# A change to a kernel

A Trainium2 kernel in raw Bass. Each change is traced through the code before it is run; then its result is given, and at the end why.

## The inputs

From the reference program:

~~~python
kernel_name = 'mk_adj_preln_d4_adj_r2_d3ea9e'
~~~

The reference program's inputs, by name, type and shape:

~~~text
x: float32 [8, 1024, 256]
adj: float32 [8, 1024, 1024]
L0_gnn_Wq_w: float32 [256, 256]
L0_gnn_Wq_b: float32 [256]
L0_gnn_Wk_w: float32 [256, 256]
L0_gnn_Wk_b: float32 [256]
L0_gnn_Wv_w: float32 [256, 256]
L0_gnn_Wv_b: float32 [256]
L1_gnn_w: float32 [256, 256]
L2_gnn_W: float32 [256, 512]
L3_gnn_Wv: float32 [256, 256]
L3_gnn_bv: float32 [256]
L3_gnn_aw: float32 [512, 1]
L3_gnn_ab: float32 [1]
L3_gnn_Wk: float32 [3, 256, 256]
L3_gnn_bk: float32 [3, 256]
~~~

## The kernel

This version passes the check below. Parts that the changes do not touch are left out, as marked.

~~~python
from contextlib import ExitStack
import concourse.bass as bass
from concourse import mybir
F32 = mybir.dt.float32
F32R = mybir.dt.float32r
ALU = mybir.AluOpType
ACT = mybir.ActivationFunctionType
P = 128
B, N, D = 8, 1024, 256
NB = N // P
FB = D // P
CH = 512
BPC = CH // P
NT = NB * (N // CH)
NV = NT // 2
RW = D + 2
ACCS = 4
S_BANK = 4
HRING = 3
R3_RING = 3
RING = 3
LN_EPS, DEG_EPS, SUM_EPS = 1e-5, 1e-6, 1e-12
LNS = 4 * NB
RES = 5 * NB
ENDS = {0: BPC, BPC: BPC + 1, BPC + 1: NB}
DEN = NB + len(ENDS)
RDEN = 2 * len(ENDS) + 1
L0, L1, L2, L3A, L3B = (NB * k for k in range(5))
BLOCKS_PE = "O4 T0 O5 T1 J0 O6 T2 J1 T3 J2 O7 T4 J3 T5 J4 F0 T6 J5 F1 T7 J6 F2 J7 F3 F4 F5 F6 F7"
BLOCKS_ACT = "N0 H0 N1 N2 H1 R0 N3 H2 R1 N4 H3 R2 N5 H4 R3 N6 H5 R4 H6 R5 N7 H7 R6 R7"
BLOCKS_DVE = ("X0 S0 X1 S1 X2 S2 H0 X3 S3 H1 X4 S4 R0 H2 R1 X5 S5 H3 X6 S6 R2 H4 R3 X7 S7 H5 R4 H6 R5 "
              "H7 R6 R7 Q0")
WEIGHTS_PE = ("O4 T0 O5 T1 J0 O6 T2 J1 I0 T3 J2 T4 I1 O7 J3 I2 T5 I3 G0 J4 G1 T6 J5 I4 T7 J6 G2 I5 J7 "
              "G3 I6 G4 I7 G5 V0 G6 V1 V2 V3 G7 V4 V5 V6 V7")
WEIGHTS_ACT = ("N0 H0 N1 N2 H1 R0 N3 H2 R1 N4 H3 R2 N5 H4 R3 N6 C0 N7 H5 G0 R4 H6 E0 H7 G1 R5 R6 E1 W0 "
               "G2 R7 E2 C1 W1 G3 E3 G4 W2 E4 G5 W3 E5 W4 E6 G6 W5 E7 W6 G7 W7 K0 K1 K2 K3")
WEIGHTS_DVE = ("X0 S0 X1 S1 X2 S2 H0 X3 S3 H1 X4 S4 R0 H2 R1 X5 S5 H3 X6 S6 R2 H4 X7 S7 R3 L0 H5 R4 H6 "
               "L1 H7 P0 R5 R6 L2 P1 R7 W0 L3 P2 W1 L4 P3 W2 L5 P4 W3 L6 P5 W4 L7 D0 Y0 Y1 Y2 Y3 P6 W5 "
               "P7 W6 W7")
WEIGHTS_POOL = "N0 N1 N2 N3 N4 N5 N6 N7 S0 S1 S2 S3 S4 K4 K5 K6 K7 S5 S6 S7 B0 B1"
TAIL_PE = "E0 E1 T4 E2 T5 E3 J4 T6 J5 T7 F4 J6 F5 J7 F6 F7"
TAIL_ACT = "N4 N5 H4 N6 H5 N7 R4 H6 R5 H7 R6 R7"
TAIL_DVE = "X4 S4 X5 X6 S5 X7 S6 S7 H4 H5 R4 H6 R5 H7 R6 R7"
FIRST_ACT = "N0 N1 N2 H0 H1 N3 H2 N4 H3 N5 H4 N6 H5 N7 H6 H7"
LAST_PE = "T0 T1 E0 E1 E2 T2 E3 T3 F4 T4 F5 T5 F6 T6 F7 T7 O4 t0 t1 O5 t2 O6 t3 O7"
LAST_ACT = "N0 N1 N2 H0 H1 K4 K5 K6 K7 N3 H2 N4 H3 N5 H4 N6 H5 N7 H6 H7 t0 t1 t2 t3"
LAST_DVE = ("S0 S1 S2 K0 K1 K2 K3 S3 S4 D4 Y4 D5 Y5 H0 Y6 Y7 H1 S5 H2 S6 H3 S7 H4 H5 H6 X0 H7 X1 X2 "
            "X3 X4 t0 t1 X5 t2 X6 t3 X7")
def gnn_program(nc, x_d, adjT_d, Wq_d, Wk_d, bq_d, bk_d, WvT_d, bv_d, w1_d, w2_d,
                wv3T_d, bv3_d, aw_d, ab_d, wk2_d, wk10_d, bk3_d, out_d):
    ctx = ExitStack()
    with ctx:
        def sb(name, shape, dt=F32):
            return ctx.enter_context(nc.sbuf_tensor(name, shape, dt))
        def sem(name):
            return ctx.enter_context(nc.semaphore(name))
        KB = 1024
        base = -(-nc.sbuf_base // 32) * 32
        sb("slab", [P, 108 * KB // 4])
        def at(name, shape, dt, off):
            return nc.alloc_sbuf_tensor_at(name, shape, dt, offset=base + off)
        a_hi = at("a_hi", [P, NB, N], F32R, 0)
        a_lo = at("a_lo", [P, NB, N], F32R, 32 * KB)
        a_work = at("a_work", [P, NB, N], F32, 32 * KB)
        t_hi = at("t_hi", [P, FB, N], F32R, 64 * KB)
        t_lo = at("t_lo", [P, FB, N], F32R, 72 * KB)
# ... lines 67 to 75 left out
        wq_raw = at("wq_raw", [P, FB, D], F32, 0)
        wk_raw = at("wk_raw", [P, FB, D], F32, 2 * KB)
        wv_raw = at("wv_raw", [P, FB, D], F32, 32 * KB)
        w1_raw = at("w1_raw", [P, FB, D], F32, 34 * KB)
        wv3_raw = at("wv3_raw", [P, FB, D], F32, 8 * KB)
        wk2_raw = at("wk2_raw", [P, FB, D], F32, 36 * KB)
        w2_raw = at("w2_raw", [P, FB, 2 * D], F32, 38 * KB)
        wk10_raw = at("wk10_raw", [P, FB, 2 * D], F32, 42 * KB)
        bk3_raw = at("bk3_raw", [P, 3, D], F32, 46 * KB)
        bq_raw = at("bq_raw", [P, FB], F32, 23 * KB)
        bk_raw = at("bk_raw", [P, FB], F32, 23 * KB + 32)
        bv3_raw = at("bv3_raw", [P, FB], F32, 23 * KB + 64)
        aw_raw = at("aw_raw", [P, 2, FB], F32, 23 * KB + 96)
        ab_raw = at("ab_raw", [P, 1], F32, 23 * KB + 128)
        bb = at("bb", [P, 2, FB], F32, 23 * KB + 160)
        aws = at("aws", [P, FB], F32, 23 * KB + 192)
        ones = at("ones", [P, P], F32, 24 * KB)
        sums = at("sums", [P, 2], F32, 25 * KB)
        bk_two = at("bk_two", [P, D], F32, 49 * KB)
        x_in = sb("x_in", [P, NB, D])
        x = sb("x", [P, NB, D])
        r_hi = [sb(f"r{k}_hi", [P, NB, RW], F32R) for k in range(2)]
        r_lo = [sb(f"r{k}_lo", [P, NB, D], F32R) for k in range(2)]
        adj_in = sb("adj_in", [P, 2, 2, CH])
        wm = [sb(f"wm_{s}", [P, FB, D], F32R) for s in ("hi", "lo")]
        wv = [sb(f"wv_{s}", [P, FB, RW], F32R) for s in ("hi", "lo")]
        w1 = [sb(f"w1_{s}", [P, FB, D], F32R) for s in ("hi", "lo")]
        w2 = [sb(f"w2_{s}", [P, FB, 2 * D], F32R) for s in ("hi", "lo")]
        wk2 = [sb(f"wk2_{s}", [P, FB, RW], F32R) for s in ("hi", "lo")]
        wk10 = [sb(f"wk10_{s}", [P, FB, 2 * D], F32R) for s in ("hi", "lo")]
        bv_row = sb("bv_row", [P, D])
# ... lines 107 to 111 left out
        mv = sb("mv", [P, NB, 2])
        ve = sb("ve", [P, NB])
        rstd = sb("rstd", [P, NB])
        nmr = sb("nmr", [P, NB])
        minus_half = sb("minus_half", [P, 1])
        tc = sb("tc", [P, FB])
        g0 = sb("g0", [P, 1])
        s0 = sb("s0", [P, 1])
# ... lines 120 to 123 left out
        esi = sb("esi", [P, NB])
        rden = sb("rden", [P, NB])
        ps = ctx.enter_context(nc.psum_tensor("ps", [P, 8, CH], F32))
        w_loaded, w_more_loaded = sem("w_loaded"), sem("w_more_loaded")
        x_loaded, stored = sem("x_loaded"), sem("stored")
        adj_loaded = [sem("adj_loaded0"), sem("adj_loaded1")]
        setup_v, setup_p, setup_a, setup_pe = sem("setup_v"), sem("setup_p"), sem("setup_a"), sem("setup_pe")
        bn_done, mv_done = sem("bn_done"), sem("mv_done")
        ve_done, rstd_done, nmr_done = sem("ve_done"), sem("rstd_done"), sem("nmr_done")
        xb_done = sem("xb_done")
        h_done, hthi_done = sem("h_done"), sem("hthi_done")
        tr_done = sem("tr_done")
        htlo_done = sem("htlo_done")
# ... lines 137 to 147 left out
        gh_done, g1_done, own_done = sem("gh_done"), sem("g1_done"), sem("own_done")
        ghi_done, glo_done, glo_late_done = sem("ghi_done"), sem("glo_done"), sem("glo_late_done")
        SETUP_BB = 2 + 2 + 1 + 3
        SETUP_T = SETUP_BB + (2 + 1 + 2) * FB
        SETUP_V = SETUP_T + 2 * FB + 4
        SETUP_P = 3 + 5 + 2
        WEIGHTS = ((wv, wv_raw), (w1, w1_raw), (w2, w2_raw), (wk2, wk2_raw), (wk10, wk10_raw))
        R_OF = {L0: 0, L1: 1, L2: 0, L3A: 1, L3B: 0}
        N_W, N_W_MORE = 8, 7
        def tr_bank(l, j):
            return 7 if j % 2 == 0 or (l == 1 and j < BPC) else 5
        def pj_bank(l, j):
            if l == 0:
                return (6, 7)[j % 2]
            return 6 if j % 2 == 0 or (l == 1 and j < BPC) else 4
        def last_use(bank, l, j):
            q = l * NB + j
            return next((p + 1 for p in range(q - 1, -1, -1) if bank(*divmod(p, NB)) == bank(l, j)), 0)
        T_BANKS = (7, 5, 7, 5)
        SI_BANKS = (0, 1)
        GH_BANKS = (2, 3, 7, 6, 5, 4, 7, 6)
        NEXT = 4
        def term(which, j):
            return terms[:, which + j // BPC, j % BPC]
        def bank_of(k):
            return slice(k.start % ACCS, k.start % ACCS + k.stop - k.start)
        def blk(j):
            return slice(j * P, (j + 1) * P)
        def pair(v):
            c, m = v // (NB // 2), v % (NB // 2) * 2
            return slice(m, m + 2), chunk(c)
        def chunk(c):
            return slice(c * CH, (c + 1) * CH)
        block = ctx.enter_context(nc.Block())
        @block.sync
        def _(sp):
            def halves(w):
                return w.rearrange("(a p) n -> p a n", p=P)
            def load_x(i):
                sp.dma_start(x_in[:], x_d[i].rearrange("(j p) d -> p j d", p=P)).then_inc(x_loaded, 16)
            def load_adj(i, s):
                c, pair_of = s % 8 // 4, s % 4
                src = adjT_d[i].rearrange("(a m p) n -> a p m n", m=2, p=P)[pair_of][:, :, chunk(c)]
                sp.dma_start(adj_in[:, s % 2], src).then_inc(adj_loaded[s % 2], 16)
            def freed(i, s):
                if s <= 9:
                    sp.wait_ge(mul_done, i * NT + 2 * (s - 1))
                    sp.wait_ge(alo_done, i * NV + s - 1)
                else:
                    sp.wait_ge(mul3_done, i * NV + s - 9)
            def graph(i, more):
                for s in range(2, 8):
                    freed(i, s)
                    load_adj(i, s)
                sp.wait_ge(res_read, i * RES + L1)
                if more:
                    load_x(i + 1)
                for s in range(8, 16):
                    freed(i, s)
                    load_adj(i, s)
                if more:
                    for s in range(16, 18):
                        freed(i, s)
                        load_adj(i + 1, s - 16)
                for j, end in ((0, 4), (4, 8)) if more else ((0, 4), (4, 6), (6, 7), (7, 8)):
                    store(i, j, end)
            def store(i, j, end):
                sp.wait_ge(out_done, i * NB + end)
                sp.dma_start(out_d[i].rearrange("(j p) d -> p j d", p=P)[:, j:end],
                             x[:, j:end]).then_inc(stored, 16)
            for dst, src in (
                (wk_raw[:], halves(Wk_d)), (wq_raw[:], halves(Wq_d)), (bq_raw[:], bq_d), (bk_raw[:], bk_d),
                (wv3_raw[:], halves(wv3T_d)), (bv3_raw[:], bv3_d), (aw_raw[:], aw_d),
                (ab_raw[:], ab_d.partition_broadcast(P)),
            ):
                sp.dma_start(dst, src).then_inc(w_loaded, 16)
            load_x(0)
            for k, (dst, src) in enumerate((
                (wv_raw[:], halves(WvT_d)), (bv_row[:], bv_d.partition_broadcast(P)),
                (w1_raw[:], halves(w1_d)), (w2_raw[:], halves(w2_d)), (wk2_raw[:], halves(wk2_d)),
                (wk10_raw[:], halves(wk10_d)), (bk3_raw[:], bk3_d.partition_broadcast(P)),
            )):
                sp.dma_start(dst, src).then_inc(w_more_loaded, 16)
                if k == 1:
                    for s in range(2):
                        load_adj(0, s)
            for i in range(B):
                graph(i, i + 1 < B)
            sp.wait_ge(stored, 16 * (1 + 2 * (B - 1) + 4))
        @block.gpsimd
        def _(pool):
            gp = nc.gpsimd
            gp.memset(ident[:], 0.0).then_inc(setup_p, 1)
            gp.memset(minus_half[:], -0.5).then_inc(setup_p, 1)
            pool.wait_ge(setup_p, 2)
            gp.affine_select(out=ident[:], in_=ident[:], compare_op=ALU.not_equal, fill=1.0, base=0,
                             pattern=[[-1, P]], channel_multiplier=1).then_inc(setup_p, 1)
            def rstds(i, l, j):
                q = l * NB + j + 1
                pool.wait_ge(mv_done, i * LNS + q)
                gp.tensor_scalar(ve[:, j:j + 1], mv[:, j, 1:2], LN_EPS, 1.0, ALU.add, ALU.mult).then_inc(ve_done, 1)
                pool.wait_ge(ve_done, i * LNS + q)
                gp.tensor_tensor(rstd[:, j:j + 1], ve[:, j:j + 1], minus_half[:], ALU.pow).then_inc(rstd_done, 1)
                pool.wait_ge(rstd_done, i * LNS + q)
                gp.tensor_scalar(nmr[:, j:j + 1], mv[:, j, 0:1], rstd[:, j:j + 1], -1.0,
                                 ALU.mult, ALU.mult).then_inc(nmr_done, 1)
            def own3(i, c):
                pool.wait_ge(g1_done, i * NB + (c + 1) * BPC)
                gp.tensor_tensor(terms[:, OWN + c], terms[:, OWN + c],
                                 bk_row[:].unsqueeze(1).broadcast_to([P, BPC, D]), ALU.add).then_inc(own_done, 1)
            def split_g(i, j):
                pool.wait_ge(ghi_done, i * NB + j + 1)
                gp.tensor_tensor(r_lo[0][:, j, 0:D], term(G1, j), r_hi[0][:, j, 0:D].bitcast(F32),
                                 ALU.subtract).then_inc(glo_late_done, 1)
            for j in range(NB):
                rstds(0, 0, j)
            steps = [3]
            def link(ins):
                steps[0] += 1
                ins.then_inc(setup_p, 1)
                pool.wait_ge(setup_p, steps[0])
            pool.wait_ge(w_more_loaded, 16 * N_W_MORE)
            for k, ((hi, lo), raw) in enumerate(WEIGHTS):
                width = raw.shape[2]
                pool.wait_ge(setup_a, k + 1)
                link(gp.tensor_tensor(lo[:, :, 0:width], raw[:], hi[:, :, 0:width].bitcast(F32), ALU.subtract))
            link(gp.tensor_tensor(bk_two[:], bk3_raw[:, 0], bk3_raw[:, 1], ALU.add))
            link(gp.tensor_tensor(bk_row[:], bk_two[:], bk3_raw[:, 2], ALU.add))
            assert steps[0] == SETUP_P
            for i in range(B):
                for v in range(NV):
                    for j in range(2 * v, min(2 * v + 2, NB)):
                        pool.wait_ge(h_done, i * LNS + j + 1)
                        gp.tensor_tensor(x_in[:, j], x_in[:, j], bv_row[:], ALU.add).then_inc(xb_done, 1)
                    for j in {4: (0, 1, 2), 5: (3,)}.get(v, ()):
                        rstds(i, 1, j)
                for j in range(BPC, NB):
                    rstds(i, 1, j)
                for j in range(NB):
                    rstds(i, 2, j)
                for what, j in WEIGHTS_POOL.split():
                    if what == "S":
                        if i + 1 < B:
                            rstds(i, NEXT, int(j))
                    else:
                        {"N": lambda i, j: rstds(i, 3, j), "B": own3, "K": split_g}[what](i, int(j))
        @block.scalar
        def _(act):
            sc = nc.scalar
            def norm(i, l, j):
                q = l * NB + j + 1
                act.wait_ge(nmr_done, i * LNS + q)
                if q > HRING:
                    act.wait_ge(tr_done, i * LNS + q - HRING)
                src = x_in if l in (0, NEXT) else x
                sc.activation(h[:, (q - 1) % HRING], src[:, j], ACT.Relu, bias=nmr[:, j:j + 1],
                              scale=rstd[:, j:j + 1]).then_inc(h_done, 1)
            def ht(i, l, j):
                act.wait_ge(tr_done, i * LNS + l * NB + j + 1)
                sc.copy(ht_hi[:, :, blk(j)],
                        ps[:, tr_bank(l, j), 0:D].rearrange("p (a n) -> p a n", a=FB)).then_inc(hthi_done, 1)
            def right(i, l, j):
                k = l % 2
                act.wait_ge(pj_done, i * LNS + l * NB + j + 1)
                if l == 2:
                    sc.copy(term(OWN, j), ps[:, pj_bank(l, j), D:2 * D])
                if l == 3:
                    if j >= R3_RING:
                        act.wait_ge(rlo_done, i * LNS + l * NB + j - R3_RING + 1)
                        act.wait_ge(sj_done, i * NB + j - R3_RING + 1)
                        act.wait_ge(si_done, i * NB + j - R3_RING + 1)
                    sc.copy(r3[:, j % R3_RING], ps[:, pj_bank(l, j), 0:D + 2]).then_inc(r3_done, 1)
                    sc.activation(esi[:, j:j + 1], ps[:, pj_bank(l, j), D + 1:D + 2], ACT.Exp,
                                  scale=-0.2).then_inc(esi_done, 1)
                sc.copy(r_hi[k][:, j, 0:D], ps[:, pj_bank(l, j), 0:D]).then_inc(rhi_done, 1)
            def adj_hi(i, v):
                mb, n = pair(v)
                act.wait_ge(adj_loaded[v % 2], i * 128 + 16 * (v // 2 + 1))
                sc.copy(a_hi[:, mb, n], adj_in[:, v % 2]).then_inc(ahi_done, 1)
            def t_split(i, l, v):
                db, c = v // 2, v % 2
                act.wait_ge(tp_done, i * 4 + l + v + 1)
                sc.activation(t_hi[:, db, chunk(c)], ps[:, T_BANKS[v]], ACT.Identity,
                              bias=tc[:, db:db + 1]).then_inc(thi_done, 1)
            def weighed(i, t):
                c, m = divmod(t, NB)
                if m == NB - 1:
                    act.wait_ge(res_done, i * RES + (c + 1) * BPC)
                else:
                    act.wait_ge(pv_done, i * (NT - 2) + t - c + 1)
            def expo(i, t):
                m = t % NB
# ... lines 340 to 346 left out
            def p_split(i, t):
                act.wait_ge(mul_done, i * NT + t + 1)
                sc.copy(p_hi[:, t % RING], p_work[:, t % RING]).then_inc(phi_done, 1)
            def si_copy(i, c):
                act.wait_ge(si_done, i * NB + (c + 1) * BPC)
                sc.mul(si8[:, chunk(c)], ps[:, SI_BANKS[c]], 0.8).then_inc(si_read, 1)
# ... lines 353 to 367 left out
            def g_split(i, j):
                act.wait_ge(res_read, i * RES + L3A + j + 1)
                sc.copy(r_hi[0][:, j, 0:D], term(G1, j)).then_inc(ghi_done, 1)
            AFTER = {9: [(norm, 0)], 10: [(norm, 1), (norm, 2)], 11: [(ht, 0)],
# ... lines 372 to 376 left out
                     "K": lambda i, l, j: g_split(i, j), "t": t_split}
            for what, j in FIRST_ACT.split():
                steps[what](0, 0, int(j))
            act.wait_ge(w_more_loaded, 16 * N_W_MORE)
            for (hi, lo), raw in WEIGHTS:
                sc.copy(hi[:, :, 0:raw.shape[2]], raw[:]).then_inc(setup_a, 1)
            act.wait_ge(setup_v, SETUP_T)
            for v in range(4):
                t_split(0, 0, v)
            act.wait_ge(setup_v, SETUP_V)
            for i in range(B):
                right(i, 0, 0)
# ... lines 389 to 410 left out
        def _(dve):
            ve_ = nc.vector
            steps = [0]
            def link(ins):
                steps[0] += 1
                ins.then_inc(setup_v, 1)
                dve.wait_ge(setup_v, steps[0])
            def split(w, dst, src):
                link(ve_.tensor_copy(dst(w[0]), src))
                link(ve_.tensor_tensor(dst(w[1]), src, dst(w[0]).bitcast(F32), ALU.subtract))
# ... lines 421 to 425 left out
            link(ve_.memset(ones[:], 1.0))
            def stats(i, l, j):
                q = l * NB + j + 1
                if l in (0, NEXT):
                    if j == 0:
                        dve.wait_ge(x_loaded, i * 16 + (16 if l == 0 else 32))
                elif l == 3:
                    dve.wait_ge(x2_done, i * NB + j + 1)
                else:
                    dve.wait_ge(res_read, i * RES + (l - 1) * NB + j + 1)
                src = x_in if l in (0, NEXT) else x
                ve_.bn_stats(bn[:, j], src[:, j]).then_inc(bn_done, 1)
                dve.wait_ge(bn_done, i * LNS + q)
                ve_.bn_aggr(mv[:, j], bn[:, j]).then_inc(mv_done, 1)
            def ht(i, l, j):
                dve.wait_ge(hthi_done, i * LNS + l * NB + j + 1)
                ve_.tensor_tensor(ht_lo[:, :, blk(j)], ps[:, tr_bank(l, j), 0:D].rearrange("p (a n) -> p a n", a=FB),
                                  ht_hi[:, :, blk(j)].bitcast(F32), ALU.subtract).then_inc(htlo_done, 1)
            def right(i, l, j):
                k = l % 2
                dve.wait_ge(rhi_done, i * LNS + l * NB + j + 1)
                last = ps[:, pj_bank(l, j), D:D + 1]
                if l == 0:
                    ve_.tensor_scalar(g[:, j:j + 1], last, g0[:], None, ALU.add)
                ve_.tensor_tensor(r_lo[k][:, j, 0:D], ps[:, pj_bank(l, j), 0:D],
                                  r_hi[k][:, j, 0:D].bitcast(F32), ALU.subtract).then_inc(rlo_done, 1)
# ... lines 452 to 459 left out
            def res0(i, j):
# ... lines 461 to 465 left out
                    dve.wait_ge(rden_done, i * RDEN + n + 1)
                if j == 0:
                    dve.wait_ge(stored, i * 32 + 16)
                dve.wait_ge(xb_done, i * NB + j + 1)
                ve_.scalar_tensor_tensor(out=x[:, j], in0=ps[:, j % ACCS, 0:D], scalar=rden[:, j:j + 1],
                                         in1=x_in[:, j], op0=ALU.mult, op1=ALU.add).then_inc(res_read, 1)
            def res1(i, j):
                dve.wait_ge(res_done, i * RES + L1 + j + 1)
                ve_.tensor_scalar(den[:, j:j + 1], ps[:, j % ACCS, D:D + 1], DEG_EPS, None,
                                  ALU.max).then_inc(den_done, 1)
                ve_.tensor_tensor(x[:, j], ps[:, j % ACCS, 0:D], x[:, j], ALU.add).then_inc(res_read, 1)
            def divide2(i, _):
                dve.wait_ge(den_done, i * DEN + NB)
                ve_.reciprocal(rden[:], den[:]).then_inc(rden_done, 1)
# ... lines 480 to 512 left out
            def adj_loads(i, s):
                dve.wait_ge(adj_loaded[s % 2], i * 128 + 16 * (s // 2 + 1))
# ... lines 515 to 525 left out
            def split_adj(i, v):
                mb, n = pair(v)
                if (i, v) == (0, 0):
                    dve.wait_ge(setup_p, SETUP_P)
                dve.wait_ge(ahi_done, i * NV + v + 1)
                ve_.tensor_tensor(a_lo[:, mb, n], adj_in[:, v % 2], a_hi[:, mb, n].bitcast(F32),
                                  ALU.subtract).then_inc(alo_done, 1)
# ... lines 533 to 550 left out
            AFTER = {8: [(stats, 0)], 9: [(stats, 1), (stats, 2)], 10: [(stats, 3)], 11: [(ht, 0)],
                     12: [(ht, 1), (right, 0)], 13: [(ht, 2), (right, 1)], 14: [(ht, 3), (right, 2)],
                     15: [(right, 3)]}
            def t_split(i, l, v):
                db, c = v // 2, v % 2
                dve.wait_ge(thi_done, i * 4 + l + v + 1)
                ve_.scalar_tensor_tensor(out=t_lo[:, db, chunk(c)], in0=ps[:, T_BANKS[v]],
                                         scalar=tc[:, db:db + 1], in1=t_hi[:, db, chunk(c)].bitcast(F32),
                                         op0=ALU.add, op1=ALU.subtract).then_inc(tlo_done, 1)
            dve.wait_ge(w_loaded, 16 * N_W)
            link(ve_.tensor_tensor(bb[:, 0], bq_raw[:], bk_raw[:], ALU.mult))
            link(ve_.tensor_tensor(aws[:], aw_raw[:, 0], aw_raw[:, 1], ALU.add))
            link(ve_.tensor_tensor(bb[:, 1], bv3_raw[:], aws[:], ALU.mult))
            assert steps[0] == SETUP_BB
            for j in range(NB):
                stats(0, 0, j)
            dve.wait_ge(setup_pe, 1)
            for fb in range(FB):
                split(wm, lambda w: w[:, fb], ps[:, fb, 0:D])
                link(ve_.tensor_copy(tc[:, fb:fb + 1], ps[:, 2 + fb, 1:2]))
                ht(0, 0, 2 * fb)
                ht(0, 0, 2 * fb + 1)
            for fb in range(FB):
                split(wv, lambda w: w[:, fb, D:D + 1], ps[:, 2 + fb, 0:1])
            assert steps[0] == SETUP_T
            for j in range(4, NB):
                ht(0, 0, j)
            t_split(0, 0, 0)
            for fb in range(FB):
                split(wk2, lambda w: w[:, fb, D:D + 2], ps[:, 2 + fb, 2:4])
            t_split(0, 0, 1)
            link(ve_.tensor_copy(sums[:, 0:1], ps[:, 4, 0:1]))
            link(ve_.tensor_copy(sums[:, 1:2], ps[:, 4, 1:2]))
            link(ve_.tensor_copy(g0[:], sums[:, 0:1]))
            link(ve_.tensor_tensor(s0[:], sums[:, 1:2], ab_raw[:], ALU.add))
            assert steps[0] == SETUP_V
            t_split(0, 0, 2)
            t_split(0, 0, 3)
            ve_.memset(u[:, 0, 0:1], 0.0).then_inc(stored, 16)
            for i in range(B):
                right(i, 0, 0)
# ... lines 592 to 617 left out
        @block.tensor
        def _(pe):
            mm = nc.tensor.matmul
            pe.wait_ge(w_loaded, 16 * N_W)
            pe.wait_ge(setup_v, SETUP_BB)
            for fb in range(FB):
                for ob in range(FB):
                    mm(ps[:, fb, 0:D], wk_raw[:, ob, blk(fb)], wq_raw[:, ob], start=ob == 0, stop=ob == 1)
                for w, vec, col in ((wk_raw, bq_raw[:].unsqueeze(1), 0), (wq_raw, bk_raw[:].unsqueeze(1), 1),
                                    (wv3_raw, aw_raw[:], 2)):
                    for ob in range(FB):
                        mm(ps[:, 2 + fb, col:col + vec.shape[1]], w[:, ob, blk(fb)], vec[:, :, ob],
                           start=ob == 0 and col == 0, stop=ob == 1, skip_group_check=True)
            pe.wait_ge(setup_p, 3)
            for ob in range(FB):
                last = mm(ps[:, 4, 0:2], ones[:], bb[:, :, ob], start=ob == 0, stop=ob == 1)
            last.then_inc(setup_pe, 1)
            def three(out, a_hi_, a_lo_, b_hi, b_lo, first, last):
                mm(out, a_hi_, b_hi, start=first, stop=False)
                mm(out[:, 0:b_lo.shape[-1]], a_hi_, b_lo, start=False, stop=False)
                return mm(out, a_lo_, b_hi, start=False, stop=last)
            def tr(i, l, j):
                q = l * NB + j
                pe.wait_ge(h_done, i * LNS + q + 1)
                if last_use(tr_bank, l, j):
                    pe.wait_ge(htlo_done, i * LNS + last_use(tr_bank, l, j))
                for fb in range(FB):
                    last = nc.tensor.transpose(ps[:, tr_bank(l, j), blk(fb)], h[:, q % HRING, blk(fb)], ident[:])
                last.then_inc(tr_done, 1)
            def pj(i, l, j):
                q = l * NB + j
                w = (wv, w1, w2, wk2)[l]
                width = w[0].shape[2]
                pe.wait_ge(htlo_done, i * LNS + q + 1)
                if (l, j) == (0, 1):
                    pe.wait_ge(tlo_done, i * 4 + 3)
                if l == 3 and j >= 2:
                    pe.wait_ge(rhi_done, i * LNS + last_use(pj_bank, l, j))
                elif last_use(pj_bank, l, j):
                    pe.wait_ge(rlo_done, i * LNS + last_use(pj_bank, l, j))
                if l == 1 and j == 0:
                    pe.wait_ge(setup_v, SETUP_V)
                    pe.wait_ge(setup_p, SETUP_P)
                for fb in range(FB):
                    last = three(ps[:, pj_bank(l, j), 0:width], ht_hi[:, fb, blk(j)], ht_lo[:, fb, blk(j)],
                                 w[0][:, fb], w[1][:, fb], fb == 0, fb == FB - 1)
                last.then_inc(pj_done, 1)
            def agg(i, a, m, j, wait=None):
                k = R_OF[a]
                n = a + j
                if m == 0 and n >= ACCS and n - L3A not in range(ACCS):
                    pe.wait_ge(res_read, i * RES + n - ACCS + 1)
                width = D if a in (L2, L3B) else RW
                last = three(ps[:, j % ACCS, 0:width], a_hi[:, m, blk(j)], a_lo[:, m, blk(j)],
                             r_hi[k][:, m, 0:width], r_lo[k][:, m, 0:D], m == 0, m == NB - 1)
                if m == NB - 1:
                    last.then_inc(res_done, 1)
# ... lines 675 to 681 left out
            def single(i, a, j):
                for m in range(NB):
                    agg(i, a, m, j)
# ... lines 685 to 733 left out
            def early(i, a, j):
                if j == 0:
                    if a == L3B:
                        pe.wait_ge(glo_done, i * BPC + BPC)
                    else:
                        pe.wait_ge(rlo_done, i * LNS + a + BPC)
                        pe.wait_ge(alo_done, i * NV + NV)
                for m in range(BPC):
                    agg(i, a, m, j)
            def t_product(i, l, v):
                db, c = v // 2, v % 2
                pe.wait_ge(htlo_done, i * LNS + l * NB + NB)
                if v >= 2:
                    pe.wait_ge(tlo_done, i * 4 + l + v - 1)
                for fb in range(FB):
                    last = three(ps[:, T_BANKS[v]], wm[0][:, fb, blk(db)], wm[1][:, fb, blk(db)],
                                 ht_hi[:, fb, chunk(c)], ht_lo[:, fb, chunk(c)], fb == 0, fb == FB - 1)
                last.then_inc(tp_done, 1)
            def si_row(i, j):
                c = j // BPC
                pe.wait_ge(r3_done, i * NB + j + 1)
                if j % BPC == 0:
                    pe.wait_ge(res_read, i * RES + L2 + BPC + SI_BANKS[c] + 1)
                nc.tensor.transpose(ps[:, SI_BANKS[c], blk(j % BPC)],
                                    r3[:, j % R3_RING, D + 1:D + 2].broadcast_to([P, P]),
                                    ident[:]).then_inc(si_done, 1)
# ... lines 760 to 772 left out
            def weighed(i, v):
                c = v // (NB // 2)
                if v == 0:
                    pe.wait_ge(g1_done, i * NB + 2)
                    pe.wait_ge(si_read, i * 2 + 2)
                pe.wait_ge(rlo_done, i * LNS + 3 * NB + min(2 * v + 2, NB))
                pe.wait_ge(wlo_done, i * NV + v + 1)
                for m in range(2 * v % NB, 2 * v % NB + 2):
                    for j in range(c * BPC, (c + 1) * BPC):
                        agg(i, L3A, m, j)
            AFTER = {10: [(tr, 0)], 11: [(tr, 1), (pj, 0)], 12: [(tr, 2), (pj, 1)],
                     13: [(tr, 3), (pj, 2)], 14: [(pj, 3)]}
            for j in range(NB):
                tr(0, 0, j)
            pe.wait_ge(setup_v, SETUP_T)
            for v in range(4):
                t_product(0, 0, v)
            pe.wait_ge(setup_p, 3 + 1)
            for i in range(B):
                pj(i, 0, 0)
                pj(i, 0, 1)
# ... lines 794 to 811 left out
def kernel(x, adj, L0_gnn_Wq_w, L0_gnn_Wq_b, L0_gnn_Wk_w, L0_gnn_Wk_b, L0_gnn_Wv_w, L0_gnn_Wv_b,
# ... lines 813 to 816 left out
    def col(v):
        return np.asarray(v).reshape(-1, P).T
    def row(v):
        return np.asarray(v).reshape(1, -1)
# ... lines 821 to 836 left out
    args = [nc.dram_tensor(n, a.shape, mybir.dt.from_np(a.dtype), kind="ExternalInput").ap()
            for n, a in arrays.items()]
    out = nc.dram_tensor("out_dram", (B, N, D), F32, kind="ExternalOutput").ap()
# ... lines 840 to 843 left out
~~~

## The check

Each version is built for the chip and then run in the instruction-level simulator with its race detector on. The run must end, and the outputs must be finite and agree with the reference within bounds. A version can fail by a data race, a semaphore race, a deadlock, NaN or inf, wrong values, a read of memory that it has not written, or a refusal by the build. The simulator fills memory that was never written with NaN and refuses most reads of bytes that still belong to an earlier tile. The race detector takes semaphore waits and drains, with what follows from them, as order. Queue order serves between TensorE's matmuls and transposes, except in the row-tile case below; on another engine it does not order a compute instruction's write after an earlier compute instruction's read, whatever the distance. It also counts as data races, when nothing orders them, two engines on one PSUM bank and 32-partition quadrant, reads included; two matmuls from different row tiles of one tiling mode into one bank and quadrant; and two Pool instructions in which different Q7 cores both read or both write the same 16 partitions, the cores being counted from each operand's start partition. A wait on an engine's compute instruction covers its earlier compute instructions. Most reads of SBUF or PSUM bytes last written under another tensor's name are refused, padding included.

## Change 1, to the kernel above

~~~diff
--- before.py
+++ after.py
@@ -41,7 +41,9 @@
 TAIL_PE = "E0 E1 T4 E2 T5 E3 J4 T6 J5 T7 F4 J6 F5 J7 F6 F7"
 TAIL_ACT = "N4 N5 H4 N6 H5 N7 R4 H6 R5 H7 R6 R7"
 TAIL_DVE = "X4 S4 X5 X6 S5 X7 S6 S7 H4 H5 R4 H6 R5 H7 R6 R7"
-FIRST_ACT = "N0 N1 N2 H0 H1 N3 H2 N4 H3 N5 H4 N6 H5 N7 H6 H7"
+FIRST_PE = "M0 M1 T0 T1 a0 T2 b0 T3 c0 T4 a1 T5 b1 t0 t1 T6 c1 T7 o0 t2 t3"
+FIRST_ACT = "N0 N1 N2 H0 H1 N3 H2 N4 H3 N5 H4 N6 H5 N7 t0 H6 t1 H7 t2 t3"
+FIRST_DVE = "S0 S1 S2 S3 S4 S5 S6 S7 B0 H0 H1 M0 H2 M1 H3 H4 H5 C0 t0 H6 t1 H7 V0 t2 t3"
 LAST_PE = "T0 T1 E0 E1 E2 T2 E3 T3 F4 T4 F5 T5 F6 T6 F7 T7 O4 t0 t1 O5 t2 O6 t3 O7"
 LAST_ACT = "N0 N1 N2 H0 H1 K4 K5 K6 K7 N3 H2 N4 H3 N5 H4 N6 H5 N7 H6 H7 t0 t1 t2 t3"
 LAST_DVE = ("S0 S1 S2 K0 K1 K2 K3 S3 S4 D4 Y4 D5 Y5 H0 Y6 Y7 H1 S5 H2 S6 H3 S7 H4 H5 H6 X0 H7 X1 X2 "
@@ -56,7 +58,7 @@
             return ctx.enter_context(nc.semaphore(name))
         KB = 1024
         base = -(-nc.sbuf_base // 32) * 32
-        sb("slab", [P, 108 * KB // 4])
+        sb("slab", [P, 124 * KB // 4])
         def at(name, shape, dt, off):
             return nc.alloc_sbuf_tensor_at(name, shape, dt, offset=base + off)
         a_hi = at("a_hi", [P, NB, N], F32R, 0)
@@ -76,12 +78,12 @@
         wq_raw = at("wq_raw", [P, FB, D], F32, 0)
         wk_raw = at("wk_raw", [P, FB, D], F32, 2 * KB)
         wv_raw = at("wv_raw", [P, FB, D], F32, 32 * KB)
-        w1_raw = at("w1_raw", [P, FB, D], F32, 34 * KB)
+        w1_raw = at("w1_raw", [P, FB, D], F32, 108 * KB)
         wv3_raw = at("wv3_raw", [P, FB, D], F32, 8 * KB)
-        wk2_raw = at("wk2_raw", [P, FB, D], F32, 36 * KB)
-        w2_raw = at("w2_raw", [P, FB, 2 * D], F32, 38 * KB)
-        wk10_raw = at("wk10_raw", [P, FB, 2 * D], F32, 42 * KB)
-        bk3_raw = at("bk3_raw", [P, 3, D], F32, 46 * KB)
+        wk2_raw = at("wk2_raw", [P, FB, D], F32, 110 * KB)
+        w2_raw = at("w2_raw", [P, FB, 2 * D], F32, 112 * KB)
+        wk10_raw = at("wk10_raw", [P, FB, 2 * D], F32, 116 * KB)
+        bk3_raw = at("bk3_raw", [P, 3, D], F32, 120 * KB)
         bq_raw = at("bq_raw", [P, FB], F32, 23 * KB)
         bk_raw = at("bk_raw", [P, FB], F32, 23 * KB + 32)
         bv3_raw = at("bv3_raw", [P, FB], F32, 23 * KB + 64)
@@ -90,12 +92,11 @@
         bb = at("bb", [P, 2, FB], F32, 23 * KB + 160)
         aws = at("aws", [P, FB], F32, 23 * KB + 192)
         ones = at("ones", [P, P], F32, 24 * KB)
-        sums = at("sums", [P, 2], F32, 25 * KB)
-        bk_two = at("bk_two", [P, D], F32, 49 * KB)
+        bk_two = at("bk_two", [P, D], F32, 123 * KB)
         x_in = sb("x_in", [P, NB, D])
-        x = sb("x", [P, NB, D])
+        x = at("x", [P, NB, D], F32, 108 * KB)
         r_hi = [sb(f"r{k}_hi", [P, NB, RW], F32R) for k in range(2)]
-        r_lo = [sb(f"r{k}_lo", [P, NB, D], F32R) for k in range(2)]
+        r_lo = [sb("r0_lo", [P, NB, D], F32R), at("r1_lo", [P, NB, D], F32R, 116 * KB)]
         adj_in = sb("adj_in", [P, 2, 2, CH])
         wm = [sb(f"wm_{s}", [P, FB, D], F32R) for s in ("hi", "lo")]
         wv = [sb(f"wv_{s}", [P, FB, RW], F32R) for s in ("hi", "lo")]
@@ -113,6 +114,7 @@
         ve = sb("ve", [P, NB])
         rstd = sb("rstd", [P, NB])
         nmr = sb("nmr", [P, NB])
+        neg = sb("neg", [P, NB])
         minus_half = sb("minus_half", [P, 1])
         tc = sb("tc", [P, FB])
         g0 = sb("g0", [P, 1])
@@ -124,10 +126,13 @@
         esi = sb("esi", [P, NB])
         rden = sb("rden", [P, NB])
         ps = ctx.enter_context(nc.psum_tensor("ps", [P, 8, CH], F32))
-        w_loaded, w_more_loaded = sem("w_loaded"), sem("w_more_loaded")
+        qk_loaded, w_loaded, wv_loaded, bv_loaded, w_more_loaded = (
+            sem("qk_loaded"), sem("w_loaded"), sem("wv_loaded"), sem("bv_loaded"), sem("w_more_loaded"))
+        x_first = [sem(f"x_first{k}") for k in range(4)]
+        neg_done = sem("neg_done")
         x_loaded, stored = sem("x_loaded"), sem("stored")
         adj_loaded = [sem("adj_loaded0"), sem("adj_loaded1")]
-        setup_v, setup_p, setup_a, setup_pe = sem("setup_v"), sem("setup_p"), sem("setup_a"), sem("setup_pe")
+        setup_v, setup_p, setup_pe = sem("setup_v"), sem("setup_p"), sem("setup_pe")
         bn_done, mv_done = sem("bn_done"), sem("mv_done")
         ve_done, rstd_done, nmr_done = sem("ve_done"), sem("rstd_done"), sem("nmr_done")
         xb_done = sem("xb_done")
@@ -148,12 +153,14 @@
         gh_done, g1_done, own_done = sem("gh_done"), sem("g1_done"), sem("own_done")
         ghi_done, glo_done, glo_late_done = sem("ghi_done"), sem("glo_done"), sem("glo_late_done")
         SETUP_BB = 2 + 2 + 1 + 3
-        SETUP_T = SETUP_BB + (2 + 1 + 2) * FB
-        SETUP_V = SETUP_T + 2 * FB + 4
-        SETUP_P = 3 + 5 + 2
+        SETUP_M = SETUP_BB + 2 * FB
+        SETUP_T = SETUP_M + 1 + 2
+        SETUP_V = SETUP_T + 2 + 2
+        SETUP_WV = 3 + 2
+        SETUP_P = SETUP_WV + 2 * 4 + 2
         WEIGHTS = ((wv, wv_raw), (w1, w1_raw), (w2, w2_raw), (wk2, wk2_raw), (wk10, wk10_raw))
         R_OF = {L0: 0, L1: 1, L2: 0, L3A: 1, L3B: 0}
-        N_W, N_W_MORE = 8, 7
+        N_QK, N_W, N_W_MORE = 2, 6, 5
         def tr_bank(l, j):
             return 7 if j % 2 == 0 or (l == 1 and j < BPC) else 5
         def pj_bank(l, j):
@@ -164,6 +171,7 @@
             q = l * NB + j
             return next((p + 1 for p in range(q - 1, -1, -1) if bank(*divmod(p, NB)) == bank(l, j)), 0)
         T_BANKS = (7, 5, 7, 5)
+        T_FIRST = (0, 1, 0, 1)
         SI_BANKS = (0, 1)
         GH_BANKS = (2, 3, 7, 6, 5, 4, 7, 6)
         NEXT = 4
@@ -178,11 +186,11 @@
             return slice(m, m + 2), chunk(c)
         def chunk(c):
             return slice(c * CH, (c + 1) * CH)
+        def halves(w):
+            return w.rearrange("(a p) n -> p a n", p=P)
         block = ctx.enter_context(nc.Block())
         @block.sync
         def _(sp):
-            def halves(w):
-                return w.rearrange("(a p) n -> p a n", p=P)
             def load_x(i):
                 sp.dma_start(x_in[:], x_d[i].rearrange("(j p) d -> p j d", p=P)).then_inc(x_loaded, 16)
             def load_adj(i, s):
@@ -215,22 +223,16 @@
                 sp.wait_ge(out_done, i * NB + end)
                 sp.dma_start(out_d[i].rearrange("(j p) d -> p j d", p=P)[:, j:end],
                              x[:, j:end]).then_inc(stored, 16)
+            for k in range(4):
+                sp.dma_start(x_in[:, 2 * k:2 * k + 2],
+                             x_d[0].rearrange("(j p) d -> p j d", p=P)[:, 2 * k:2 * k + 2]).then_inc(x_first[k], 16)
+            for s in range(2):
+                load_adj(0, s)
             for dst, src in (
-                (wk_raw[:], halves(Wk_d)), (wq_raw[:], halves(Wq_d)), (bq_raw[:], bq_d), (bk_raw[:], bk_d),
-                (wv3_raw[:], halves(wv3T_d)), (bv3_raw[:], bv3_d), (aw_raw[:], aw_d),
-                (ab_raw[:], ab_d.partition_broadcast(P)),
-            ):
-                sp.dma_start(dst, src).then_inc(w_loaded, 16)
-            load_x(0)
-            for k, (dst, src) in enumerate((
-                (wv_raw[:], halves(WvT_d)), (bv_row[:], bv_d.partition_broadcast(P)),
                 (w1_raw[:], halves(w1_d)), (w2_raw[:], halves(w2_d)), (wk2_raw[:], halves(wk2_d)),
                 (wk10_raw[:], halves(wk10_d)), (bk3_raw[:], bk3_d.partition_broadcast(P)),
-            )):
+            ):
                 sp.dma_start(dst, src).then_inc(w_more_loaded, 16)
-                if k == 1:
-                    for s in range(2):
-                        load_adj(0, s)
             for i in range(B):
                 graph(i, i + 1 < B)
             sp.wait_ge(stored, 16 * (1 + 2 * (B - 1) + 4))
@@ -259,21 +261,40 @@
                 pool.wait_ge(ghi_done, i * NB + j + 1)
                 gp.tensor_tensor(r_lo[0][:, j, 0:D], term(G1, j), r_hi[0][:, j, 0:D].bitcast(F32),
                                  ALU.subtract).then_inc(glo_late_done, 1)
-            for j in range(NB):
-                rstds(0, 0, j)
+            def rstds_first(k):
+                n = slice(k.start, k.stop)
+                count = k.stop - k.start
+                pool.wait_ge(mv_done, k.stop)
+                gp.tensor_scalar(ve[:, n], mv[:, n, 1], LN_EPS, 1.0, ALU.add, ALU.mult).then_inc(ve_done, count)
+                gp.tensor_scalar(neg[:, n], mv[:, n, 0], -1.0, 1.0, ALU.mult, ALU.mult).then_inc(neg_done, count)
+                pool.wait_ge(ve_done, k.stop)
+                gp.tensor_tensor(rstd[:, n], ve[:, n], minus_half[:].broadcast_to([P, count]),
+                                 ALU.pow).then_inc(rstd_done, count)
+                pool.wait_ge(neg_done, k.stop)
+                pool.wait_ge(rstd_done, k.stop)
+                gp.tensor_tensor(nmr[:, n], neg[:, n], rstd[:, n], ALU.mult).then_inc(nmr_done, count)
+            rstds_first(range(0, 2))
+            rstds_first(range(2, 4))
+            rstds_first(range(4, 8))
             steps = [3]
             def link(ins):
                 steps[0] += 1
                 ins.then_inc(setup_p, 1)
                 pool.wait_ge(setup_p, steps[0])
-            pool.wait_ge(w_more_loaded, 16 * N_W_MORE)
             for k, ((hi, lo), raw) in enumerate(WEIGHTS):
                 width = raw.shape[2]
-                pool.wait_ge(setup_a, k + 1)
+                if k == 0:
+                    pool.wait_ge(wv_loaded, 16)
+                elif k == 1:
+                    pool.wait_ge(w_more_loaded, 16 * N_W_MORE)
+                link(gp.tensor_copy(hi[:, :, 0:width], raw[:]))
                 link(gp.tensor_tensor(lo[:, :, 0:width], raw[:], hi[:, :, 0:width].bitcast(F32), ALU.subtract))
+                if k == 0:
+                    assert steps[0] == SETUP_WV
             link(gp.tensor_tensor(bk_two[:], bk3_raw[:, 0], bk3_raw[:, 1], ALU.add))
             link(gp.tensor_tensor(bk_row[:], bk_two[:], bk3_raw[:, 2], ALU.add))
             assert steps[0] == SETUP_P
+            pool.wait_ge(bv_loaded, 16)
             for i in range(B):
                 for v in range(NV):
                     for j in range(2 * v, min(2 * v + 2, NB)):
@@ -294,6 +315,14 @@
         @block.scalar
         def _(act):
             sc = nc.scalar
+            for dst, src, loaded in (
+                (wk_raw[:], halves(Wk_d), qk_loaded), (wq_raw[:], halves(Wq_d), qk_loaded),
+                (wv_raw[:], halves(WvT_d), wv_loaded), (bq_raw[:], bq_d, w_loaded), (bk_raw[:], bk_d, w_loaded),
+                (wv3_raw[:], halves(wv3T_d), w_loaded), (bv3_raw[:], bv3_d, w_loaded), (aw_raw[:], aw_d, w_loaded),
+                (ab_raw[:], ab_d.partition_broadcast(P), w_loaded),
+                (bv_row[:], bv_d.partition_broadcast(P), bv_loaded),
+            ):
+                act.dma_start(dst, src).then_inc(loaded, 16)
             def norm(i, l, j):
                 q = l * NB + j + 1
                 act.wait_ge(nmr_done, i * LNS + q)
@@ -325,9 +354,12 @@
                 act.wait_ge(adj_loaded[v % 2], i * 128 + 16 * (v // 2 + 1))
                 sc.copy(a_hi[:, mb, n], adj_in[:, v % 2]).then_inc(ahi_done, 1)
             def t_split(i, l, v):
-                db, c = v // 2, v % 2
+                db, c = v % 2, v // 2
+                if (i, l, v) == (0, 0, 0):
+                    act.wait_ge(setup_v, SETUP_T)
                 act.wait_ge(tp_done, i * 4 + l + v + 1)
-                sc.activation(t_hi[:, db, chunk(c)], ps[:, T_BANKS[v]], ACT.Identity,
+                bank = (T_FIRST if (i, l) == (0, 0) else T_BANKS)[v]
+                sc.activation(t_hi[:, db, chunk(c)], ps[:, bank], ACT.Identity,
                               bias=tc[:, db:db + 1]).then_inc(thi_done, 1)
             def weighed(i, t):
                 c, m = divmod(t, NB)
@@ -377,12 +409,6 @@
                      "K": lambda i, l, j: g_split(i, j), "t": t_split}
             for what, j in FIRST_ACT.split():
                 steps[what](0, 0, int(j))
-            act.wait_ge(w_more_loaded, 16 * N_W_MORE)
-            for (hi, lo), raw in WEIGHTS:
-                sc.copy(hi[:, :, 0:raw.shape[2]], raw[:]).then_inc(setup_a, 1)
-            act.wait_ge(setup_v, SETUP_T)
-            for v in range(4):
-                t_split(0, 0, v)
             act.wait_ge(setup_v, SETUP_V)
             for i in range(B):
                 right(i, 0, 0)
@@ -426,9 +452,11 @@
             link(ve_.memset(ones[:], 1.0))
             def stats(i, l, j):
                 q = l * NB + j + 1
-                if l in (0, NEXT):
+                if l == 0:
+                    dve.wait_ge(x_first[j // 2], 16)
+                elif l == NEXT:
                     if j == 0:
-                        dve.wait_ge(x_loaded, i * 16 + (16 if l == 0 else 32))
+                        dve.wait_ge(x_loaded, i * 16 + 16)
                 elif l == 3:
                     dve.wait_ge(x2_done, i * NB + j + 1)
                 else:
@@ -466,6 +494,7 @@
                     dve.wait_ge(rden_done, i * RDEN + n + 1)
                 if j == 0:
                     dve.wait_ge(stored, i * 32 + 16)
+                    dve.wait_ge(setup_p, SETUP_P)
                 dve.wait_ge(xb_done, i * NB + j + 1)
                 ve_.scalar_tensor_tensor(out=x[:, j], in0=ps[:, j % ACCS, 0:D], scalar=rden[:, j:j + 1],
                                          in1=x_in[:, j], op0=ALU.mult, op1=ALU.add).then_inc(res_read, 1)
@@ -526,7 +555,7 @@
             def split_adj(i, v):
                 mb, n = pair(v)
                 if (i, v) == (0, 0):
-                    dve.wait_ge(setup_p, SETUP_P)
+                    dve.wait_ge(setup_p, SETUP_WV)
                 dve.wait_ge(ahi_done, i * NV + v + 1)
                 ve_.tensor_tensor(a_lo[:, mb, n], adj_in[:, v % 2], a_hi[:, mb, n].bitcast(F32),
                                   ALU.subtract).then_inc(alo_done, 1)
@@ -552,40 +581,36 @@
                      12: [(ht, 1), (right, 0)], 13: [(ht, 2), (right, 1)], 14: [(ht, 3), (right, 2)],
                      15: [(right, 3)]}
             def t_split(i, l, v):
-                db, c = v // 2, v % 2
+                db, c = v % 2, v // 2
                 dve.wait_ge(thi_done, i * 4 + l + v + 1)
-                ve_.scalar_tensor_tensor(out=t_lo[:, db, chunk(c)], in0=ps[:, T_BANKS[v]],
+                bank = (T_FIRST if (i, l) == (0, 0) else T_BANKS)[v]
+                ve_.scalar_tensor_tensor(out=t_lo[:, db, chunk(c)], in0=ps[:, bank],
                                          scalar=tc[:, db:db + 1], in1=t_hi[:, db, chunk(c)].bitcast(F32),
                                          op0=ALU.add, op1=ALU.subtract).then_inc(tlo_done, 1)
-            dve.wait_ge(w_loaded, 16 * N_W)
-            link(ve_.tensor_tensor(bb[:, 0], bq_raw[:], bk_raw[:], ALU.mult))
-            link(ve_.tensor_tensor(aws[:], aw_raw[:, 0], aw_raw[:, 1], ALU.add))
-            link(ve_.tensor_tensor(bb[:, 1], bv3_raw[:], aws[:], ALU.mult))
-            assert steps[0] == SETUP_BB
-            for j in range(NB):
-                stats(0, 0, j)
-            dve.wait_ge(setup_pe, 1)
-            for fb in range(FB):
+            def biases(i, l, _):
+                dve.wait_ge(w_loaded, 16 * N_W)
+                link(ve_.tensor_tensor(bb[:, 0], bq_raw[:], bk_raw[:], ALU.mult))
+                link(ve_.tensor_tensor(aws[:], aw_raw[:, 0], aw_raw[:, 1], ALU.add))
+                link(ve_.tensor_tensor(bb[:, 1], bv3_raw[:], aws[:], ALU.mult))
+                assert steps[0] == SETUP_BB
+            def m_split(i, l, fb):
+                dve.wait_ge(setup_pe, 1)
                 split(wm, lambda w: w[:, fb], ps[:, fb, 0:D])
-                link(ve_.tensor_copy(tc[:, fb:fb + 1], ps[:, 2 + fb, 1:2]))
-                ht(0, 0, 2 * fb)
-                ht(0, 0, 2 * fb + 1)
-            for fb in range(FB):
-                split(wv, lambda w: w[:, fb, D:D + 1], ps[:, 2 + fb, 0:1])
-            assert steps[0] == SETUP_T
-            for j in range(4, NB):
-                ht(0, 0, j)
-            t_split(0, 0, 0)
-            for fb in range(FB):
-                split(wk2, lambda w: w[:, fb, D:D + 2], ps[:, 2 + fb, 2:4])
-            t_split(0, 0, 1)
-            link(ve_.tensor_copy(sums[:, 0:1], ps[:, 4, 0:1]))
-            link(ve_.tensor_copy(sums[:, 1:2], ps[:, 4, 1:2]))
-            link(ve_.tensor_copy(g0[:], sums[:, 0:1]))
-            link(ve_.tensor_tensor(s0[:], sums[:, 1:2], ab_raw[:], ALU.add))
-            assert steps[0] == SETUP_V
-            t_split(0, 0, 2)
-            t_split(0, 0, 3)
+            def columns(i, l, _):
+                assert steps[0] == SETUP_M
+                dve.wait_ge(setup_pe, 2)
+                link(ve_.tensor_copy(tc[:], ps[:, 2:4, 1]))
+                split(wv, lambda w: w[:, :, D:D + 1], ps[:, 2:4, 0:1])
+                assert steps[0] == SETUP_T
+            def more_columns(i, l, _):
+                split(wk2, lambda w: w[:, :, D:D + 2], ps[:, 2:4, 2:4])
+                dve.wait_ge(setup_pe, 3)
+                link(ve_.tensor_copy(g0[:], ps[:, 4, 0:1]))
+                link(ve_.tensor_tensor(s0[:], ps[:, 4, 1:2], ab_raw[:], ALU.add))
+                assert steps[0] == SETUP_V
+            for what, j in FIRST_DVE.split():
+                {"S": stats, "H": ht, "t": t_split, "B": biases, "M": m_split, "C": columns,
+                 "V": more_columns}[what](0, 0, int(j))
             ve_.memset(u[:, 0, 0:1], 0.0).then_inc(stored, 16)
             for i in range(B):
                 right(i, 0, 0)
@@ -618,26 +643,34 @@
         @block.tensor
         def _(pe):
             mm = nc.tensor.matmul
-            pe.wait_ge(w_loaded, 16 * N_W)
-            pe.wait_ge(setup_v, SETUP_BB)
-            for fb in range(FB):
+            def m_product(fb):
+                pe.wait_ge(qk_loaded, 16 * N_QK)
                 for ob in range(FB):
-                    mm(ps[:, fb, 0:D], wk_raw[:, ob, blk(fb)], wq_raw[:, ob], start=ob == 0, stop=ob == 1)
-                for w, vec, col in ((wk_raw, bq_raw[:].unsqueeze(1), 0), (wq_raw, bk_raw[:].unsqueeze(1), 1),
-                                    (wv3_raw, aw_raw[:], 2)):
-                    for ob in range(FB):
-                        mm(ps[:, 2 + fb, col:col + vec.shape[1]], w[:, ob, blk(fb)], vec[:, :, ob],
-                           start=ob == 0 and col == 0, stop=ob == 1, skip_group_check=True)
-            pe.wait_ge(setup_p, 3)
-            for ob in range(FB):
-                last = mm(ps[:, 4, 0:2], ones[:], bb[:, :, ob], start=ob == 0, stop=ob == 1)
-            last.then_inc(setup_pe, 1)
+                    last = mm(ps[:, fb, 0:D], wk_raw[:, ob, blk(fb)], wq_raw[:, ob], start=ob == 0, stop=ob == 1)
+                if fb == FB - 1:
+                    last.then_inc(setup_pe, 1)
+            def column(k, fb):
+                w, vec, col = ((wk_raw, bq_raw[:].unsqueeze(1), 0), (wq_raw, bk_raw[:].unsqueeze(1), 1),
+                               (wv3_raw, aw_raw[:], 2))[k]
+                pe.wait_ge(w_loaded, 16 * N_W)
+                for ob in range(FB):
+                    last = mm(ps[:, 2 + fb, col:col + vec.shape[1]], w[:, ob, blk(fb)], vec[:, :, ob],
+                              start=ob == 0 and col == 0, stop=ob == 1, skip_group_check=True)
+                if (k, fb) == (2, FB - 1):
+                    last.then_inc(setup_pe, 1)
+            def bias_sums():
+                pe.wait_ge(setup_v, SETUP_BB)
+                for ob in range(FB):
+                    last = mm(ps[:, 4, 0:2], ones[:], bb[:, :, ob], start=ob == 0, stop=ob == 1)
+                last.then_inc(setup_pe, 1)
             def three(out, a_hi_, a_lo_, b_hi, b_lo, first, last):
                 mm(out, a_hi_, b_hi, start=first, stop=False)
                 mm(out[:, 0:b_lo.shape[-1]], a_hi_, b_lo, start=False, stop=False)
                 return mm(out, a_lo_, b_hi, start=False, stop=last)
             def tr(i, l, j):
                 q = l * NB + j
+                if (i, q) == (0, 0):
+                    pe.wait_ge(setup_p, 3)
                 pe.wait_ge(h_done, i * LNS + q + 1)
                 if last_use(tr_bank, l, j):
                     pe.wait_ge(htlo_done, i * LNS + last_use(tr_bank, l, j))
@@ -651,6 +684,9 @@
                 pe.wait_ge(htlo_done, i * LNS + q + 1)
                 if (l, j) == (0, 1):
                     pe.wait_ge(tlo_done, i * 4 + 3)
+                if (i, l, j) == (0, 0, 0):
+                    pe.wait_ge(setup_v, SETUP_T)
+                    pe.wait_ge(setup_p, SETUP_WV)
                 if l == 3 and j >= 2:
                     pe.wait_ge(rhi_done, i * LNS + last_use(pj_bank, l, j))
                 elif last_use(pj_bank, l, j):
@@ -741,12 +777,15 @@
                 for m in range(BPC):
                     agg(i, a, m, j)
             def t_product(i, l, v):
-                db, c = v // 2, v % 2
-                pe.wait_ge(htlo_done, i * LNS + l * NB + NB)
+                db, c = v % 2, v // 2
+                if (i, l, v) == (0, 0, 0):
+                    pe.wait_ge(setup_v, SETUP_M)
+                pe.wait_ge(htlo_done, i * LNS + l * NB + (BPC * (c + 1) if l == 0 else NB))
                 if v >= 2:
                     pe.wait_ge(tlo_done, i * 4 + l + v - 1)
+                bank = (T_FIRST if (i, l) == (0, 0) else T_BANKS)[v]
                 for fb in range(FB):
-                    last = three(ps[:, T_BANKS[v]], wm[0][:, fb, blk(db)], wm[1][:, fb, blk(db)],
+                    last = three(ps[:, bank], wm[0][:, fb, blk(db)], wm[1][:, fb, blk(db)],
                                  ht_hi[:, fb, chunk(c)], ht_lo[:, fb, chunk(c)], fb == 0, fb == FB - 1)
                 last.then_inc(tp_done, 1)
             def si_row(i, j):
@@ -782,12 +821,18 @@
                         agg(i, L3A, m, j)
             AFTER = {10: [(tr, 0)], 11: [(tr, 1), (pj, 0)], 12: [(tr, 2), (pj, 1)],
                      13: [(tr, 3), (pj, 2)], 14: [(pj, 3)]}
-            for j in range(NB):
-                tr(0, 0, j)
-            pe.wait_ge(setup_v, SETUP_T)
-            for v in range(4):
-                t_product(0, 0, v)
-            pe.wait_ge(setup_p, 3 + 1)
+            for what, j in FIRST_PE.split():
+                j = int(j)
+                if what == "M":
+                    m_product(j)
+                elif what == "T":
+                    tr(0, 0, j)
+                elif what == "t":
+                    t_product(0, 0, j)
+                elif what == "o":
+                    bias_sums()
+                else:
+                    column("abc".index(what), j)
             for i in range(B):
                 pj(i, 0, 0)
                 pj(i, 0, 1)
~~~

### Trace

1. The diff, in its order.
 - Strings: adds `FIRST_PE` and `FIRST_DVE`, and puts `t0..t3` in `FIRST_ACT`.
 - Slab: 108 to 124 KB. Five raws, `bk_two`, `x` and `r1_lo` move above 108 KB; `sums` goes and `neg` comes.
 - Semaphores: adds `qk_loaded`, `wv_loaded`, `bv_loaded`, `x_first[4]` and `neg_done`; `setup_a` goes. Constants `SETUP_*` and `N_*` change, and `T_FIRST` is banks 0,1,0,1.
 - SP: four x loads, adj early, five weights. ACT now issues ten DMAs.
 - Pool: `rstds_first`, and it makes the `hi` weights itself. `bv_loaded` wait added.
 - ACT, DVE, PE: `t_split`/`t_product` swap `db` and `c`. Setup is split into lettered steps. Waits in `stats`, `res0`, `split_adj`, `tr` and `pj` change.

2. Space. `x` is 8*256*4 = 8192 bytes, and so is `r1_lo`. Both leave the `sb` list while the slab grows by 16384, so the net is `neg`, 32 bytes per partition before padding. Upper layout in KB: `w1_raw` 108-110, `wk2_raw` 110-112, `w2_raw` 112-116, `wk10_raw` 116-120, `bk3_raw` 120-123, `bk_two` 123-124. No overlap, and `x` 108-116 plus `r1_lo` 116-124 ends at the slab's end.

3. Can `x` be written while a raw is still read? The printed first write is `res0` j=0, behind `dve.wait_ge(setup_p, SETUP_P)`. Pool's count: 3, then wv copy and subtract = 5 = `SETUP_WV`, four more pairs = 13, two bias adds = 15 = `SETUP_P`. Each `link` waits on its own count. Pool waited `w_more_loaded` 80 = 16*5, the full total, so the DMA writes are covered too.
 `r1_lo` is written by `right` with l=1, after `rhi_done` from a projection that PE issues only after `pe.wait_ge(setup_p, SETUP_P)`. Closed as well.

4. `wv_raw` stays at 32 KB under `a_lo`. `split_adj(0, 0)` now waits only for 5. With the other raws gone from 34-50 KB, the pair at steps 4 and 5 is the whole set of readers. `a_lo` is safe.

5. The `a_hi` region (0-32 KB) holds wk, wq, wv3, the bias raws and `ones`. ACT still has `act.wait_ge(setup_v, SETUP_V)` before its graph loop. That count follows `setup_pe` 3 (all PE readers, in PE order) and the read of `ab_raw` in `s0`. The removed ACT block carried waits for `w_more_loaded` and `SETUP_T`; the second is now in `t_split` for (0,0,0), and the first has no reader left on ACT.

6. DVE counts. `SETUP_BB` = 8: five before, partly in left-out lines, plus three in `biases`. `M0 M1` give 12 = `SETUP_M`. `columns` gives 1+2 = 15 = `SETUP_T`. `more_columns` gives 2+2 = 19 = `SETUP_V`. Every assert holds in the order B, M, M, C, V of `FIRST_DVE`.

7. Does the interleaving deadlock?
 - PE M0, M1 need only `qk_loaded` 32, from two DMAs. T0, T1 need `setup_p` 3 and h 1, 2. T2 needs htlo 1, T3 needs 2, T4 needs 3, T5 needs 4.
 - DVE before H3 needs `w_loaded` 96 = six DMAs and `setup_pe` 1 from M1, already issued. ACT N3 needs tr 1, N5 needs 3, N6 needs 4 and N7 needs 5, each fed in time.
 - PE t0 needs `setup_v` 12 and htlo 4, both before C0 on DVE. T6 needs h 7 and htlo 5 (DVE H4, also before C0). Then c1 raises `setup_pe` to 2.
 - DVE reaches C0 after H5, whose ACT H5 needs tr 6. C0 gets its 2 and raises `setup_v` to 15, which frees ACT t0. DVE t0 follows.
 - T7 needs h 8 (N7, before ACT t0) and htlo 6. o0 gives `setup_pe` 3 for V0. t2 needs htlo 8 and tlo 1, t3 needs tlo 2; ACT H6, t1, H7 precede t2 and are fed by T6, t1 and T7. The walk ends with every wait met.

8. PSUM banks. M products use 0 and 1, read by DVE `m_split`; PE t0 overwrites bank 0 after `SETUP_M`, when both reads are done. t2 reuses bank 0 after tlo 1, t3 bank 1 after tlo 2, and DVE's read itself waits for ACT's through `thi_done`. Banks 2 and 3 are read by `columns` only after c1. `more_columns` rereads them, and the aggregations into 2 and 3 need `r_lo`, produced later on DVE by `right`. Bank 4 is read in V0 before DVE t2; `pj(0,1)` waits tlo 3 before the loop goes on to scores.
 Bank 7: `pj(0,1)` follows t2, which waited htlo 8, so transposes 4 and 6 are evacuated.

9. Accumulation bits. Per fb the order stays a, b, c, with `start` only on col 0. The Trainium skill's PSUM page says `first_mm` clears the bank's bits and later flagless matmuls overwrite where clear and add where set. Col 1 and cols 2:4 therefore overwrite at ob=0 and add at ob=1; the interleaved transposes go to 5 and 7.

10. Swapped `db, c` for later graphs. ACT, DVE and PE all use `v % 2, v // 2`, so the piece in each bank matches. l is `NEXT` there, so `t_product` takes NB, not the shorter wait; for graph 0, chunk 0 needs blocks 0-3 and waits htlo 4. Does a consumer rely on the old order? Chunk 0 used to need v=0 and v=2, now v=0 and v=1; chunk 1 still needs v=3. Waits sufficient before remain so. `score` and slab lines 67 to 75 are left out, so an alias under `t_hi` cannot be settled.

11. Pool statistics. `rstds_first(range(0,2))` waits mv 2, writes `ve` and `neg`, then waits `ve_done` 2, `neg_done` 2 and `rstd_done` 2 before reading. All totals reach 8, so `rstds(0,1,0)` waiting for 9 agrees. Increments of 2 and 4 on a compute instruction: is more than 1 legal? The skill's overview speaks of 1, yet `ve_.memset(u[:, 0, 0:1], 0.0).then_inc(stored, 16)` stands in the version that builds.
 `gp.tensor_copy` into F32R is new on Pool, SBUF to SBUF; Pool already writes F32R `lo`, and the `lo` subtraction takes whatever `hi` became. In `wv` and `wk2`, columns D on belong to DVE and are disjoint.

12. x loads. `stats(0,0,j)` waits `x_first[j//2]`, one DMA each. `load_x(i+1)` alone now feeds `x_loaded`, so NEXT's `i*16+16` is right. `bv_row` is read by Pool after `bv_loaded` 16. `ident` is covered by `setup_p` 3 at T0. `pj(0,0,0)` waits `SETUP_T` and `SETUP_WV` for `wv`; `pj` l=1 waits both totals for the rest.

13. Weighing. No fault follows from the printed lines. The riskiest new access is `x` and `r1_lo` over the raw weights, closed by `dve.wait_ge(setup_p, SETUP_P)` in `res0`. Left over are the hidden slab aliases and Pool's F32R copy. The forecast is a pass.

Verdict before the run: it passes the check (chance of passing: 85 in 100).

### Result

The version passed the check. It also gave the right result on a Trainium2 chip.

## Why change 1 passed

A near version failed with a data race:

~~~text
PsumBankConflict: PSUM bank conflict (core 0): PE WRITE(ps) and the earlier Activation READ(ps) both use PSUM bank 5, partitions 0-31, and nothing orders them: the earlier instruction is Activation instruction #232 and engine PE is only synchronized with Activation instructions through #231.
Prior Instruction I-2749 : ACT TensorCopy wait:S[tr_done]>=40 out=[dt.float32r@ht_hi_60_set+896:[[2048, 128], [1024, 2], [1, 128]]] in=[dt.float32@ps_set+2560:[[4096, 128], [1, 256]]]  update:S[hthi_done]++1
[cut]
~~~

From that version to this one:

~~~diff
--- before.py
+++ after.py
@@ -781,5 +781,5 @@
                 if (i, l, v) == (0, 0, 0):
                     pe.wait_ge(setup_v, SETUP_M)
-                pe.wait_ge(htlo_done, i * LNS + l * NB + BPC * (c + 1))
+                pe.wait_ge(htlo_done, i * LNS + l * NB + (BPC * (c + 1) if l == 0 else NB))
                 if v >= 2:
                     pe.wait_ge(tlo_done, i * 4 + l + v - 1)
~~~

The place most easily broken is the wait in `t_product`, which now serves two cases. For graph 0 with l = 0 the products go to `T_FIRST` banks 0 and 1, while the transposes use 7 and 5. A wait for four or eight split blocks is then only an operand wait. For l = `NEXT` the products go to `T_BANKS`, the same banks 7 and 5, so the wait must also show that every block has been evacuated. The condition `(BPC * (c + 1) if l == 0 else NB)` gives 32 + 8 = 40 there.

The near version waited for 32 + 4 = 36 at v = 0 and 1. Its message names an ACT read that waited `tr_done` >= 40, with input offset 2560 = 5 * 512 (bank 5) and output offset 896 = 7 * 128: `ht` of block 7 for the next graph. The PE write is not named; likely it is `t_product` v = 1, whose bank is 5 and which follows T7 in `LAST_PE`. With 40, PE waits for DVE's last `ht`, which itself waited on `hthi_done`, so the ACT read is ordered too.

The kernel before the change always waited `l * NB + NB`. The deciding rule comes from the message and the PSUM page: two engines on one bank and quadrant must be ordered, reads included.

The trace in hindsight. The forecast was right. Step 10 decided it: "l is `NEXT` there, so `t_product` takes NB, not the shorter wait". It treated this as an operand question and did not say that bank 5 is still being evacuated there, which is what the near version's message shows. Step 8 covered graph 0's banks. The result settles step 10's doubt about aliases in the left-out slab lines and, by the chip run as well, step 11's doubts about increments of 2 and 4 and Pool's F32R copy. Step 6 rested partly on left-out lines for the first five DVE increments, and step 10 on the left-out `score`.

To carry over. When a wait is shortened to just the operands a matmul reads, check for every caller whether the old count also protected the PSUM bank being written; a shorter wait is safe only where waits or drains, with what follows from them, still order every earlier access by another engine to that bank and quadrant.
